# Router gate weights from a top-8 exponential sum, extra PE warm-up matmuls around the second MLP product, and a new split of the final stores

A Trainium2 kernel in raw Bass, reviewed for correctness before it was run.

## The reference

~~~python
import numpy as np
import jax
import jax.numpy as jnp
def _softmax(x, axis=-1):
    return jax.nn.softmax(x, axis=axis)
def _gelu(x):
    return jax.nn.gelu(x, approximate=True)
def _silu(x):
    return jax.nn.silu(x)
def _sigmoid(x):
    return jax.nn.sigmoid(x)
def _layernorm(x, axis=-1, eps=1e-05):
    m = jnp.mean(x, axis=axis, keepdims=True)
    v = jnp.var(x, axis=axis, keepdims=True)
    return (x - m) / jnp.sqrt(v + eps)
def _scatter_add(tgt, idx, src, axis=0):
    return tgt.at[idx].add(src)
def _segment_sum(src, seg, n):
    return jax.ops.segment_sum(src, seg, n)
kernel_name = 'mk_audio_tower_d1_tok_audfeat2048_r4_778e33'
def setup_inputs(seed: int=0):
    np.random.seed(seed)
    _w = jnp.asarray
    def _rec_inputs():
        import jax
        import jax.numpy as jnp
        _rk = jax.random.key(seed)
        x = -0.000392918 + 0.999932 * jax.random.normal(jax.random.fold_in(_rk, 1), (64, 125, 64), jnp.float32)
        return x
    x = _rec_inputs()
    def _L0_tok_setup():
        import jax, jax.numpy as jnp
        import numpy as np
        TIN = 16
        FEAT = 64
        IN_DIM = TIN * FEAT
        HDIM = 512
        EPS = 1e-06
        def layer_norm(x, gamma, beta, eps):
            mu = jnp.mean(x, axis=-1, keepdims=True)
            var = jnp.mean(jnp.square(x - mu), axis=-1, keepdims=True)
            return (x - mu) * jax.lax.rsqrt(var + eps) * gamma + beta
        key = jax.random.key(seed)
        ks = jax.random.split(key, 4)
        x = jax.random.normal(ks[0], (64, 1024, FEAT), dtype=jnp.float32)
        W = jax.random.normal(ks[1], (IN_DIM, HDIM), dtype=jnp.float32) / np.sqrt(IN_DIM)
        b = jnp.zeros((HDIM,), dtype=jnp.float32)
        g1 = jnp.ones((IN_DIM,), dtype=jnp.float32)
        b1 = jnp.zeros((IN_DIM,), dtype=jnp.float32)
        g2 = jnp.ones((HDIM,), dtype=jnp.float32)
        b2 = jnp.zeros((HDIM,), dtype=jnp.float32)
        return {'x': x, 'W': W, 'b': b, 'g1': g1, 'b1': b1, 'g2': g2, 'b2': b2}
    _L0_tok_all = _L0_tok_setup()
    _L0_tok_in = {k: v for k, v in _L0_tok_all.items() if k in ('W', 'b', 'g1', 'b1', 'g2', 'b2')}
    del _L0_tok_all
    def _L0_attn_setup():
        import jax, jax.numpy as jnp
        import numpy as np
        EPS_NORM = 1e-06
        EPS_Q = 1e-05
        def rmsnorm(x, g):
            var = jnp.mean(jnp.square(x), axis=-1, keepdims=True)
            return x * jax.lax.rsqrt(var + EPS_NORM) * g
        def act_quant(x):
            scale = 127.0 / jnp.clip(jnp.max(jnp.abs(x), axis=-1, keepdims=True), EPS_Q, None)
            return jnp.clip(jnp.round(x * scale), -128.0, 127.0) / scale
        def weight_quant(w):
            scale = 1.0 / jnp.clip(jnp.mean(jnp.abs(w)), EPS_Q, None)
            return jnp.clip(jnp.round(w * scale), -1.0, 1.0) / scale
        def ste(x, fn):
            return x + jax.lax.stop_gradient(fn(x) - x)
        def bitlinear(x, w, g):
            xn = rmsnorm(x, g)
            xq = ste(xn, act_quant)
            wq = ste(w, weight_quant)
            return jnp.einsum('bsd,od->bso', xq, wq)
        key = jax.random.key(seed)
        k1, k2, k3 = jax.random.split(key, 3)
        B, S, D, I = (4, 1024, 512, 1408)
        x = jax.random.normal(k1, (B, S, D), dtype=jnp.float32)
        w_gate = jax.random.normal(k2, (2 * I, D), dtype=jnp.float32) * D ** (-0.5)
        g_gate = jnp.ones((D,), dtype=jnp.float32)
        w_down = jax.random.normal(k3, (D, I), dtype=jnp.float32) * I ** (-0.5)
        g_down = jnp.ones((I,), dtype=jnp.float32)
        return {'x': x, 'w_gate': w_gate, 'g_gate': g_gate, 'w_down': w_down, 'g_down': g_down}
    _L0_attn_all = _L0_attn_setup()
    _L0_attn_in = {k: v for k, v in _L0_attn_all.items() if k in ('w_gate', 'g_gate', 'w_down', 'g_down')}
    del _L0_attn_all
    def _L0_ffn_setup():
        import jax, jax.numpy as jnp
        import numpy as np
        B, S, H, E, K, I = (2, 256, 512, 32, 8, 192)
        key = jax.random.key(seed)
        ks = jax.random.split(key, 5)
        scaled = lambda k, shp, fan: jax.random.normal(k, shp, jnp.float32) * fan ** (-0.5)
        return {'hidden_states': jax.random.normal(ks[0], (B, S, H), jnp.float32), 'router_w': scaled(ks[1], (E, H), H), 'w_gate': scaled(ks[2], (E, H, I), H), 'w_up': scaled(ks[3], (E, H, I), H), 'w_down': scaled(ks[4], (E, I, H), I)}
    _L0_ffn_all = _L0_ffn_setup()
    _L0_ffn_in = {k: v for k, v in _L0_ffn_all.items() if k in ('router_w', 'w_gate', 'w_up', 'w_down')}
    del _L0_ffn_all
    return {'x': x, 'L0_tok_W': _L0_tok_in['W'], 'L0_tok_b': _L0_tok_in['b'], 'L0_tok_g1': _L0_tok_in['g1'], 'L0_tok_b1': _L0_tok_in['b1'], 'L0_tok_g2': _L0_tok_in['g2'], 'L0_tok_b2': _L0_tok_in['b2'], 'L0_attn_w_gate': _L0_attn_in['w_gate'], 'L0_attn_g_gate': _L0_attn_in['g_gate'], 'L0_attn_w_down': _L0_attn_in['w_down'], 'L0_attn_g_down': _L0_attn_in['g_down'], 'L0_ffn_router_w': _L0_ffn_in['router_w'], 'L0_ffn_w_gate': _L0_ffn_in['w_gate'], 'L0_ffn_w_up': _L0_ffn_in['w_up'], 'L0_ffn_w_down': _L0_ffn_in['w_down']}
def reference(x, L0_tok_W, L0_tok_b, L0_tok_g1, L0_tok_b1, L0_tok_g2, L0_tok_b2, L0_attn_w_gate, L0_attn_g_gate, L0_attn_w_down, L0_attn_g_down, L0_ffn_router_w, L0_ffn_w_gate, L0_ffn_w_up, L0_ffn_w_down):
    import jax
    import jax.numpy as jnp
    def _L0_tok_ref(x, W, b, g1, b1, g2, b2):
        import jax, jax.numpy as jnp
        import numpy as np
        TIN = 16
        FEAT = 64
        IN_DIM = TIN * FEAT
        HDIM = 512
        EPS = 1e-06
        def layer_norm(x, gamma, beta, eps):
            mu = jnp.mean(x, axis=-1, keepdims=True)
            var = jnp.mean(jnp.square(x - mu), axis=-1, keepdims=True)
            return (x - mu) * jax.lax.rsqrt(var + eps) * gamma + beta
        bsz, T, F = x.shape
        n_patch = T // TIN
        x = x[:, :n_patch * TIN, :].reshape(bsz, n_patch, TIN * F)
        x = layer_norm(x, g1, b1, EPS)
        x = jnp.einsum('bpd,dh->bph', x, W) + b
        return layer_norm(x, g2, b2, EPS)
    def _L0_attn_ref(x, w_gate, g_gate, w_down, g_down):
        import jax, jax.numpy as jnp
        import numpy as np
        EPS_NORM = 1e-06
        EPS_Q = 1e-05
        def rmsnorm(x, g):
            var = jnp.mean(jnp.square(x), axis=-1, keepdims=True)
            return x * jax.lax.rsqrt(var + EPS_NORM) * g
        def act_quant(x):
            scale = 127.0 / jnp.clip(jnp.max(jnp.abs(x), axis=-1, keepdims=True), EPS_Q, None)
            return jnp.clip(jnp.round(x * scale), -128.0, 127.0) / scale
        def weight_quant(w):
            scale = 1.0 / jnp.clip(jnp.mean(jnp.abs(w)), EPS_Q, None)
            return jnp.clip(jnp.round(w * scale), -1.0, 1.0) / scale
        def ste(x, fn):
            return x + jax.lax.stop_gradient(fn(x) - x)
        def bitlinear(x, w, g):
            xn = rmsnorm(x, g)
            xq = ste(xn, act_quant)
            wq = ste(w, weight_quant)
            return jnp.einsum('bsd,od->bso', xq, wq)
        y = bitlinear(x, w_gate, g_gate)
        gate, v = jnp.split(y, 2, axis=-1)
        swiglu_out = gate * jax.nn.sigmoid(gate) * v
        z = bitlinear(swiglu_out, w_down, g_down)
        return z
    def _L0_ffn_ref(hidden_states, router_w, w_gate, w_up, w_down):
        import jax, jax.numpy as jnp
        import numpy as np
        B, S, H, E, K, I = (2, 256, 512, 32, 8, 192)
        Bq, Sq, Hd = hidden_states.shape
        x = hidden_states.reshape(-1, Hd)
        logits = x @ router_w.T
        probs = jax.nn.softmax(logits.astype(jnp.float32), axis=-1)
        rw, sel = jax.lax.top_k(probs, K)
        rw = rw / jnp.sum(rw, axis=-1, keepdims=True)
        rw = rw.astype(x.dtype)
        def body(acc, operand):
            e, wg, wu, wd = operand
            w_e = jnp.sum(jnp.where(sel == e, rw, jnp.zeros_like(rw)), axis=-1)
            h = jax.nn.silu(x @ wg) * (x @ wu)
            return (acc + h @ wd * w_e[:, None], None)
        acc0 = jnp.zeros_like(x)
        acc, _ = jax.lax.scan(body, acc0, (jnp.arange(E), w_gate, w_up, w_down))
        return acc.reshape(Bq, Sq, Hd)
    h = _L0_tok_ref(x, L0_tok_W, L0_tok_b, L0_tok_g1, L0_tok_b1, L0_tok_g2, L0_tok_b2)
    h = h + _L0_attn_ref(_layernorm(h, axis=-1), L0_attn_w_gate, L0_attn_g_gate, L0_attn_w_down, L0_attn_g_down)
    h = h + _L0_ffn_ref(_layernorm(h, axis=-1), L0_ffn_router_w, L0_ffn_w_gate, L0_ffn_w_up, L0_ffn_w_down)
    return h
_drawn_inputs = setup_inputs
def setup_inputs(seed=0):
    import zlib
    import numpy as np
    out = dict(_drawn_inputs(seed))
    spreads = {'L0_tok_b': (0.0, 0.1),
     'L0_tok_g1': (1.0, 0.2),
     'L0_tok_b1': (0.0, 0.1),
     'L0_tok_g2': (1.0, 0.2),
     'L0_tok_b2': (0.0, 0.1),
     'L0_attn_g_gate': (1.0, 0.2),
     'L0_attn_g_down': (1.0, 0.2)}
    factors = {}
    for name, (base, spread) in spreads.items():
        noise = np.random.default_rng([zlib.crc32(name.encode()), seed]).standard_normal(out[name].shape)
        drawn = base * np.exp(spread * noise) if base else spread * noise
        out[name] = jnp.asarray(drawn.astype(out[name].dtype))
    for name, factor in factors.items():
        out[name] = (out[name] * factor).astype(out[name].dtype)
    return out
~~~

## The kernel before

This version passed the check below.

Parts that the change does not touch are left out, as marked.

~~~python
import concourse.bass as bass
from concourse import mybir
from contextlib import ExitStack
F32 = mybir.dt.float32
F32R = mybir.dt.float32r
BF16 = mybir.dt.bfloat16
F16 = mybir.dt.float16
I32 = mybir.dt.int32
ALU = mybir.AluOpType
ACT = mybir.ActivationFunctionType
AX = mybir.AxisListType
NB, NPATCH, TIN, FEAT = 64, 7, 16, 64
TOK = NB * NPATCH
NG, G = 4, TOK // 4
KIN = TIN * FEAT
KC = KIN // 128
D = 512
DC = D // 128
I1 = 1408
IC = I1 // 128
NE, TOPK, IE = 32, 8, 192
P = 128
LIST = 32
LEAD = 4
NL = 96
ROW = D + NE
ROWS = P + TOK
IB = IE - P
WG = 2 * 4 * IE
WCOLS = WG + 2 * D
MAGIC = 1.5 * 2.0 ** 23
QUANT_MAGIC = MAGIC + 0x3E00
R = 12
NLIST = 8
EPS6, EPS5 = 1e-6, 1e-5
UNPICKED = 1024.0
N_ROOTS = 6 * NG
# ... lines 38 to 74 left out
def program(nc, x, w_tok, vecs, gb1, w_in, w_down, g_down, w_router, we_gate_up, we_down, out):
    rows_dram = nc.dram_tensor("token_rows", (ROWS, ROW), F32).ap()
    acc_dram = [nc.dram_tensor(f"sum{n}", (ROWS, D), F32).ap() for n in range(2)]
    ctx = ExitStack()
    with ctx:
        def sb(name, shape, dt):
            return ctx.enter_context(nc.sbuf_tensor(name, shape, dt))
        def sem(name):
            return ctx.enter_context(nc.semaphore(name))
# ... lines 84 to 147 left out
        abs_tot = sb("abs_tot", [128, 2], F32)
        zeros = sb("zeros", [128, ROW], F32)
        wmean = sb("wmean", [128, 2], F32)
        wscale = sb("wscale", [128, 2], F32)
        ident = sb("ident", [128, 128], F32)
        ident16 = sb("ident16", [128, 128], BF16)
        ident_h = sb("ident_h", [128, 128], F16)
        unmask16 = sb("unmask16", [G, G], BF16)
# ... lines 156 to 159 left out
        root_out = sb("root_out", [G, N_ROOTS], F32)
        ranked = sb("ranked", [128, 2 * TOK], F32)
        before = ranked[0:G, :].bitcast(BF16).rearrange("p (g t) -> p g t", g=NG)
        where = ranked[:, :].rearrange("p (s t) -> p s t", s=2)
        rw_t = sb("rw_t", [128, DC, NE], F32)
        logits = sb("logits", [G, NG, NE], F32)
        minus_one = sb("minus_one", [128, 1], F32)
        magic = sb("magic", [128, 1], F32)
        neg_magic = sb("neg_magic", [128, 1], F32)
        unshift = sb("unshift", [128, 1], F32)
        fscale = sb("fscale", [G, NG], F32)
        zapped = sb("zapped", [G, NE], F32)
        top8 = sb("top8", [G, 8], F32)
        neg_max = sb("neg_max", [G, NG], F32)
        expo = sb("expo", [G, NG, NE], F32)
        esum = sb("esum", [G, NG], F32)
        picked = sb("picked", [G, NG, NE], F32)
        psum8 = sb("psum8", [G, NG], F32)
        mask = sb("mask", [G, NG, NE], BF16)
        count = sb("count", [NE, 1], F32)
        n_over = sb("n_over", [NE, 1], F32)
        start = sb("start", [NE, 1], F32)
        iota_e = sb("iota_e", [NE, 1], F32)
        iota_e16 = sb("iota_e16", [NE, 1], F16)
        iota_t = sb("iota_t", [NE, NL], F32)
        before_e = sb("before_e", [NE, NE], F32)
        ones16 = sb("ones16", [NE, 128], F16)
        far16 = sb("far16", [1, NE], F16)
        t_a = sb("t_a", [NE, NL], F32)
# ... lines 189 to 193 left out
        pairs_i = sb("pairs_i", [1, 1], I32)
        token = sb("token", [128, TOK], F16)
        iota_p = sb("iota_p", [128, 1], F32)
        iota_p2 = sb("iota_p2", [128, 1], F32)
# ... lines 198 to 207 left out
        ps = ctx.enter_context(nc.psum_tensor("ps", [128, 8, 512], F32))
# ... lines 209 to 215 left out
        HALF = I1 // 2
        POOL_COLS = 5 * 128
# ... lines 218 to 290 left out
        logit_done = sem("logit_done")
        logit_read = sem("logit_read")
        max_ready = sem("max_ready")
        exp_ready = sem("exp_ready")
        gate_ready = sem("gate_ready")
        rows_out = sem("rows_out")
        sums_ready = sem("sums_ready")
        gather_go = sem("gather_go")
        scatter_go = sem("scatter_go")
        mask_ready = sem("mask_ready")
        rank_done = sem("rank_done")
        count_done = sem("count_done")
        share_ready = sem("share_ready")
        count_ready = sem("count_ready")
        place_ready = sem("place_ready")
        over_ready = sem("over_ready")
        start_done = sem("start_done")
        owner_ready = sem("owner_ready")
        tables_done = sem("tables_done")
        table_ready = sem("table_ready")
        table_read = sem("table_read")
        pick_ready = sem("pick_ready")
        owns_ready = sem("owns_ready")
        weight_ready = sem("weight_ready")
        where_ready = sem("where_ready")
# ... lines 316 to 336 left out
        ABS_COLS = (slice(0, 8), slice(8, 8 + DC))
        ABS_PART = [0, 3, 6, 9, 11, 14, 17, 20, 22]
        WIN_PART = [0, 6, 11, 17, 22]
        DOWN_PART = [0, 3, 6, 9, 11]
# ... lines 341 to 346 left out
        def bcast(v, n):
            return v.rearrange("(a n) -> a n", a=1).broadcast_to([G, n])
        def store(eng, g, n_pairs, done):
            eng.wait_ge(fin_ready, 4 * n_pairs + g)
            eng.dma_start(out_v[:, g, :], result[:, g, :]).then_inc(done, 16)
        @block.sync
        def _(sp):
# ... lines 354 to 373 left out
            sp.dma_start(rw_t[:, :, :], w_router.rearrange("p (c e) -> p c e", c=DC)).then_inc(ld_late, 16)
            sp.wait_ge(consts, 1)
            sp.dma_start(rows_dram[0:P, :], zeros[:, :]).then_inc(rows_out, 16)
            for n in range(2):
# ... lines 378 to 395 left out
            for t in (4, 5, 6):
                load_expert(t)
            sp.wait_ge(swg_ready, gained(NG - 1))
            sp.wait_ge(swg_rest_ready, 1)
            sp.wait_ge(ssq2_ready, NG)
            load_expert(7)
            load_expert(8)
            sp.wait_ge(q2t_done, NG + 1)
            load_expert(9)
            for g in range(NG):
                sp.wait_ge(row_ready, g + 1)
                sp.dma_start(rows_v[:, g, 0:D], rows[:, g, 0:D]).then_inc(rows_out, 16)
            sp.wait_ge(gate_ready, 1)
            sp.dma_start(rows_v[:, :, D:ROW], rows[:, :, D:ROW]).then_inc(rows_out, 16)
            sp.wait_ge(z_done, NG)
            sp.wait_ge(xt_done, 1)
            load_expert(10)
            load_expert(11)
            for t in range(R, NE):
                sp.wait_ge(gu_done, t - R + 1)
                load_gate_up(t, t % R)
                sp.wait_ge(y_done, t - R + 1)
                load_down(t, t % R)
            for k, n_pairs in pairs_of(sp, pairs_i, table_ready):
                for n in range(NLIST):
                    s = (NE + n) % R
                    e = sp.value_load(owner_row[0:1, bass.ds(NLIST * k + n, 1)], min_val=0, max_val=NE - 1)
                    sp.wait_ge(gu_done, R * k + (NE - R + n + 1))
                    load_gate_up(bass.ds(e, 1), s)
                    sp.wait_ge(y_done, R * k + (NE - R + n + 1))
                    load_down(bass.ds(e, 1), s)
            for g in (0, 2):
                store(sp, g, n_pairs, out_done)
            sp.wait_ge(out_done, 16 * 2)
        @block.gpsimd
        def _(pool):
            chain = [0]
            def link(ins):
                chain[0] += 1
                ins.then_inc(pool_chain, 1)
                pool.wait_ge(pool_chain, chain[0])
            link(nc.gpsimd.memset(ones[:, :], 1.0))
            link(nc.gpsimd.memset(ident[:, :], 0.0))
            link(nc.gpsimd.affine_select(out=ident[:, :], in_=ident[:, :], compare_op=ALU.not_equal, fill=1.0,
                                         base=0, pattern=[[-1, 128]], channel_multiplier=1))
            link(nc.gpsimd.tensor_copy(ident16[:, :], ident[:, :]))
            nc.gpsimd.tensor_copy(ident_h[:, :], ident[:, :])
            link(nc.gpsimd.memset(unmask16[:, :], 0.0))
            nc.gpsimd.affine_select(out=unmask16[:, :], in_=unmask16[:, :], compare_op=ALU.not_equal, fill=-UNPICKED,
                                    base=0, pattern=[[-1, G]], channel_multiplier=1)
            nc.gpsimd.memset(one16[:, :], 1.0)
            link(nc.gpsimd.memset(minus_half[:, :], -0.5))
            nc.gpsimd.memset(minus_one[:, :], -1.0)
            nc.gpsimd.memset(magic[:, :], QUANT_MAGIC)
            nc.gpsimd.memset(neg_magic[:, :], -MAGIC)
            nc.gpsimd.memset(unshift[:, :], -1536.0)
            nc.gpsimd.memset(zeros[:, :], 0.0).then_inc(consts, 1)
            roots = [0]
            def root(count=1):
                for _ in range(count):
                    n = roots[0]
# ... lines 457 to 470 left out
            def order_masks():
                link(nc.gpsimd.memset(before[:, :, :], 2.0))
                yield
                nc.gpsimd.affine_select(out=before[:, :, :], in_=before[:, :, :], compare_op=ALU.is_gt, fill=0.0,
                                        base=0, pattern=[[-G, NG], [1, TOK]], channel_multiplier=-1).then_inc(consts, 1)
                yield
            def routing_consts():
                link(nc.gpsimd.memset(before_e[:, :], 1.0))
                nc.gpsimd.affine_select(out=before_e[:, :], in_=before_e[:, :], compare_op=ALU.is_gt, fill=0.0,
                                        base=0, pattern=[[1, NE]], channel_multiplier=-1).then_inc(consts, 1)
                nc.gpsimd.memset(ones16[:, :], 1.0).then_inc(consts, 1)
                nc.gpsimd.memset(far16[:, :], UNPICKED).then_inc(consts, 1)
                for t, pattern, base, mult in ((iota_e, [[0, 1]], 0, 1), (iota_e16, [[0, 1]], 0, 1), (iota_t, [[1, NL]], 0, 0),
                                               (token, [[1, NG], [NG, G]], P, 0),
                                               (iota_p, [[0, 1]], 0, 1), (iota_p2, [[0, 1]], 0, 2)):
                    nc.gpsimd.iota(t[:, :], pattern=pattern, base=base, channel_multiplier=mult,
                                   allow_small_or_imprecise_dtypes=True).then_inc(consts, 1)
            def levels_down(m):
                if m == 0:
# ... lines 490 to 529 left out
            def scatter(m):
# ... lines 531 to 538 left out
                nc.gpsimd.indirect_dma_start(acc_dram[m.two][:, :],
                                             bass.IndirectOffsetOnAxis(ap=add_idx[:, m.eight:m.eight + 1], axis=0),
                                             y[:, m.four, :], None, compute_op=ALU.add).then_inc(added[m.two], 16)
            pool.wait_ge(rows_out, 16 * (NG + 2))
            for t in range(LEAD):
# ... lines 544 to 560 left out
            for i in range(2):
                pool.wait_ge(ld_got[i], 16 * n_pairs + 16 * (NE // 8 + 1))
        @block.scalar
        def _(act):
# ... lines 565 to 582 left out
            scrapped = []
            def scrap(sem_, count):
                if scrapped:
                    act.wait_ge(*scrapped.pop())
                scrapped.append((sem_, count))
            def abs_in(n):
# ... lines 589 to 591 left out
                nc.scalar.activation(junk[:, 0:(b - a) * D], w_in_raw[:, a:b, :].rearrange("p b d -> p (b d)"), ACT.Abs,
                                     accum_out=abs_sum[:, n:n + 1]).then_inc(abs_in_ready, 1)
            def abs_down(m):
                act.wait_ge(ld_wdown[m], 16)
                a, b = DOWN_PART[m], DOWN_PART[m + 1]
                scrap(abs_down_ready, m + 1)
                nc.scalar.activation(junk[:, 0:(b - a) * D], w_down_raw[:, a:b, :].rearrange("p c d -> p (c d)"), ACT.Abs,
                                     accum_out=abs_sum[:, 8 + m:9 + m]).then_inc(abs_down_ready, 1)
            def copy_q1t(g):
                act.wait_ge(q1t_done, g + 1)
                nc.scalar.activation(q1_t[:, :, g * G:(g + 1) * G],
                                     q1t_part(g).bitcast(F16).rearrange("p (c t) -> p c t", c=DC),
                                     ACT.Identity, scale=1024.0, bias=unshift[:, 0:1]).then_inc(q1t_ready, 1)
            def sign_in(n):
                act.wait_ge(level_ready, n + 1)
                if n == 0:
                    act.wait_ge(bias_done, NG)
                nc.scalar.activation(w_t4[:, :, 2 * n * 128:(2 * n + 2) * 128].rearrange("p c (b q) -> p b c q", b=2),
                                     w_in_raw[:, 2 * n:2 * n + 2, :].rearrange("p b (c q) -> p b c q", c=DC), ACT.Sign,
                                     bias=neg_magic[:, 0:1]).then_inc(wt_ready, 1)
            def sign_down(m):
                act.wait_ge(pool_level_ready, m + 1)
# ... lines 614 to 616 left out
            def silu1(g):
# ... lines 618 to 623 left out
                nc.scalar.activation(swi[:, g % 2, :], bank(0, 3)[0:G, 0:I1], ACT.Silu, scale=deq[:, g:g + 1]
                                     ).then_inc(sig_ready, 1)
            act.wait_ge(consts, 1)
            prepare(0, ACT.Silu)
            spread(1)
# ... lines 629 to 658 left out
            def square2(g):
                act.wait_ge(swi_ready, g + 1)
                scrap(ssq2_ready, g + 1)
                nc.scalar.activation(junk[0:G, 0:I1], swi[:, g % 2, :], ACT.Square, accum_out=ssq[:, 4 + g:5 + g]
                                     ).then_inc(ssq2_ready, 1)
            def scale2(g, first=True, last=True):
                act.wait_ge(fscale_ready, g + 1)
                a, b = 0 if first else 6 * 128, I1 if last else 6 * 128
                nc.scalar.activation(swg[:, g % 2, a:b], swg[:, g % 2, a:b], ACT.Identity, scale=fscale[:, g:g + 1],
                                     bias=magic[0:G, 0:1]).then_inc(scaled_ready, 1)
            def copy_part(g, n):
                (a, b), src = q2t_parts(g)[n]
# ... lines 671 to 699 left out
            copy_q2t(1)
            scale2(2)
            square2(3)
            prepare(1, ACT.Exp)
            copy_q2t(2)
            scale2(3, last=False)
            scale2(3, first=False)
            copy_last_q2t(0)
            copy_xrt(0)
            copy_last_q2t(1)
            def exponents(g):
                act.wait_ge(max_ready, g + 1)
                nc.scalar.activation(expo[:, g, :], logits[:, g, :], ACT.Exp, bias=neg_max[:, g:g + 1],
                                     accum_out=esum[:, g:g + 1]).then_inc(exp_ready, 1)
            copy_xrt(1)
            copy_xrt(2)
            exponents(0)
            copy_xrt(3)
            for g in range(1, NG):
                exponents(g)
            act.wait_ge(rank_done, 1)
            nc.scalar.activation(place[:, :], bank(0)[0:NE, 0:TOK], ACT.Copy).then_inc(place_ready, 1)
            prepare(2, ACT.Silu)
            def x_turned(m):
                act.wait_ge(xt_done, m.upto())
                nc.scalar.activation(x_t[:, m.two, :, :], bank(2 + m.two).rearrange("p (c t) -> p c t", c=4), ACT.Copy
# ... lines 726 to 751 left out
            y_out(Tile(NE - 2))
            for k, n_pairs in pairs_of(act, pairs_i, table_ready):
                two = [Quad(k, 0), Quad(k, 1)]
                for m in two:
                    act.wait_ge(gu_done, m.lists(3))
                    silu(m)
                act.wait_ge(fin_ready, 4 * k + 3)
                for m in two:
                    act.wait_ge(added[m.i], 16 * (NE // 2))
                    act.dma_start(part[m.i][:, :, :], acc_v[m.i]).then_inc(ld_part[m.i], 16)
                for m in two:
                    y_list_out(m)
                for i in range(2):
                    x_turned(Quad(k + 1, i))
            for g in (1, 3):
                store(act, g, n_pairs, act_out_done)
            act.wait_ge(act_out_done, 16 * 2)
        @block.tensor
        def _(pe):
            def transpose_patch(g):
                pe.wait_ge(xhat_ready, g + 1)
                if g >= 2:
                    pe.wait_ge(patch_act, g - 1)
                    pe.wait_ge(patch_dve, g - 1)
                for c in range(KC):
                    last = nc.tensor.transpose(patch_bank(g, c), xt[:, g, c::KC], ident[0:G, 0:G])
                last.then_inc(t1_done, 1)
            def spread_row(n):
                if n == 1:
                    pe.wait_ge(ld_vec, 16)
                nc.tensor.matmul(bank(2 + n)[0:G, :], ones[0:1, 0:G], vec_row[:, n * D:(n + 1) * D], start=True, stop=True
                                 ).then_inc(bc_done, 1)
            def tok_bias(g):
                if g == 1:
                    pe.wait_ge(bc_ready, 1)
                if g >= 2:
                    pe.wait_ge(tok_read, g - 1)
                nc.tensor.matmul(bank(2 + g % 2)[0:G, :], ones[0:1, 0:G], vec_row[:, 0:D], start=True, stop=False
                                 ).then_inc(bias_done, 1)
            def tok_product(g, first, end):
# ... lines 792 to 823 left out
            def gate_product(g, first=0, end=3):
                if first == 0:
                    if g == 0:
                        pe.wait_ge(tok_read, 3)
                    else:
                        pe.wait_ge(sig_ready, g)
                    pe.wait_ge(q1t_ready, g + 1)
                last = products(g, 0, first, end)
# ... lines 832 to 855 left out
                (a, b), dst = q2t_parts(g)[n]
                for c in range(a, b):
                    last = nc.tensor.transpose(dst[:, (c - a) * G // 2:(c - a + 1) * G // 2].bitcast(F16),
                                               low_half(swg[:, g % 2, c * 128:(c + 1) * 128]), ident_h[0:G, 0:G])
                return last
            def transpose_q2(g):
                pe.wait_ge(scaled_ready, g + 1)
                if g == 0:
                    pe.wait_ge(q1t_ready, NG)
                if g in (1, 2):
                    pe.wait_ge(q2t_ready, g)
                turn_part(g, 0)
                if g in (1, 2):
                    pe.wait_ge(z_read, g)
                turn_part(g, 1).then_inc(q2t_done, 1)
            def transpose_last_q2(n):
                pe.wait_ge(scaled_ready, NG + n)
                turn_part(NG - 1, n).then_inc(q2t_done, 1)
            def mlp_out(g, first=0, end=IC):
                pe.wait_ge(q2t_ready, NG + 1 if first else g + 1)
                if g == 0:
                    pe.wait_ge(wd_ready, DC)
                if g in (1, 2):
                    pe.wait_ge(z_read, g)
                for c in range(first, end):
# ... lines 881 to 884 left out
            def transpose_row(g):
# ... lines 886 to 888 left out
                for c in range(DC):
                    last = nc.tensor.transpose(bank(3 + g % 2)[:, c * G:(c + 1) * G], rows[:, g, c * 128:(c + 1) * 128],
                                               ident[0:G, 0:G])
                last.then_inc(xrt_done, 1)
            def logits_product(g):
# ... lines 894 to 900 left out
                last.then_inc(logit_done, 1)
            pe.wait_ge(consts, 1)
            spread_row(1)
            spread_row(2)
# ... lines 905 to 929 left out
            transpose_q1(3)
            gate_product(2)
            value_product(2)
            gate_product(3, 0, 1)
            transpose_q2(0)
            gate_product(3, 1, 3)
            mlp_out(0)
            value_product(3, 0, 1)
            transpose_q2(1)
            value_product(3, 1, 3)
            mlp_out(1)
            transpose_q2(2)
            mlp_out(2)
            transpose_last_q2(0)
            transpose_last_q2(1)
            transpose_row(0)
            mlp_out(3, 0, 6)
            mlp_out(3, 6, IC)
            transpose_row(1)
            transpose_row(2)
            logits_product(0)
            logits_product(1)
            logits_product(2)
            def rank(g):
                pe.wait_ge(mask_ready, g + 1)
                nc.tensor.matmul(bank(0)[0:NE, g * G:(g + 1) * G], mask[:, g, :], unmask16[:, :], start=False, stop=False)
                return nc.tensor.matmul(bank(0)[0:NE, 0:TOK], mask[:, g, :], before[:, g, :], start=False, stop=g == NG - 1)
            pe.wait_ge(consts, 11)
            nc.tensor.matmul(bank(0)[0:NE, 0:TOK], far16[:, :], ones16[0:1, 0:1].broadcast_to([1, TOK]), start=True, stop=False)
            transpose_row(3)
            rank(0)
# ... lines 961 to 964 left out
            for g in range(NG):
                last = nc.tensor.matmul(bank(1)[0:NE, 0:1], mask[:, g, :], one16[:, :], start=g == 0, stop=g == NG - 1)
            last.then_inc(count_done, 1)
            def place_row(m):
                pe.wait_ge(idx_ready, m.upto(-1))
                nc.tensor.matmul(bank(7)[:, 0:TOK], ident16[0:NE, m.t:m.t + 1].broadcast_to([NE, 128]), place[:, :],
                                 start=True, stop=True).then_inc(place_done, 1)
            def place_lists(m):
                pe.wait_ge(idx_ready, m.upto(-1))
                pe.wait_ge(pick_ready, 2 * m.k + (m.i + 1))
                nc.tensor.matmul(bank(7)[:, TOK:TOK + NE], pick[:, m.i, :], ident_h[0:NE, 0:NE], start=True, stop=True)
                nc.tensor.matmul(bank(7)[:, 0:TOK], pick[:, m.i, :], place[:, :], start=True, stop=True).then_inc(place_done, 1)
            def gate_up(m):
                wg = gate_up_of(m.slot)
# ... lines 979 to 1047 left out
                                                start=m.i == 0, stop=m.i == 1)
                    last.then_inc(spread_done, 1)
            def list_starts():
                pe.wait_ge(over_ready, 1)
                nc.tensor.matmul(bank(6)[0:NE, 2 * P:2 * P + 1], before_e[:, :], n_over[:, :], start=True, stop=True)
                nc.tensor.matmul(bank(6)[0:1, 2 * P + 1:2 * P + 2], n_over[:, :], ones[0:NE, 0:1], start=True, stop=True
                                 ).then_inc(start_done, 1)
            def list_tables():
                pe.wait_ge(owner_ready, 1)
                nc.tensor.matmul(bank(6)[:, 2 * P:2 * P + NL], ones16[:, :], shift[:, :], start=True, stop=True)
                nc.tensor.matmul(bank(6)[0:1, 2 * P + NL:2 * P + 2 * NL], iota_e16[:, :], owner[:, :], start=True, stop=True
                                 ).then_inc(tables_done, 1)
            def keep_busy(count):
                for _ in range(count):
                    nc.tensor.matmul(bank(3)[:, 0:TOK], ident16[0:G, :], before[:, 0, :], start=True, stop=True)
            pe.wait_ge(place_ready, 1)
            for t, b in ((0, 7), (1, 4), (2, 5), (3, 6)):
                nc.tensor.matmul(bank(b)[:, 0:TOK], ident16[0:NE, t:t + 1].broadcast_to([NE, 128]), place[:, :],
                                 start=True, stop=True).then_inc(place_done, 1)
            pe.wait_ge(count_ready, 1)
            for n in range(LEAD):
                pe.wait_ge(idx_ready, n + 1)
                keep_busy(3)
            pe.wait_ge(gather_go, 3)
            keep_busy(4)
            transpose_x(Tile(0))
            for t in range(NE):
# ... lines 1075 to 1121 left out
        def _(dve):
            chain = [0]
            def mark(ins):
                chain[0] += 1
                ins.then_inc(dve_chain, 1)
                return chain[0]
            def link(ins):
                dve.wait_ge(dve_chain, mark(ins))
            def moments(src, n, slot):
# ... lines 1131 to 1134 left out
            PATCH, TOKEN, HIDDEN, ROWS_ = (k * NG for k in range(4))
# ... lines 1136 to 1207 left out
            def weight_scale(which, size, nth):
# ... lines 1209 to 1211 left out
                link(nc.vector.tensor_scalar(wmean[:, w], abs_tot[:, w], 1.0 / size, EPS5, ALU.mult, ALU.max))
                nc.vector.reciprocal(wscale[:, w], wmean[:, w]).then_inc(tot_read, 1)
                dve.wait_ge(tot_read, nth)
            def product_scale(g):
# ... lines 1216 to 1220 left out
            def value_part(g):
                v = swi[:, g % 2, :]
                dve.wait_ge(value_done, g + 1)
                dve.wait_ge(sig_ready, g + 1)
                nc.vector.scalar_tensor_tensor(v, bank(3, 3)[0:G, 0:I1], deq[:, g:g + 1], v, ALU.mult, ALU.mult
                                               ).then_inc(swi_ready, 1)
# ... lines 1227 to 1237 left out
            def down_largest(g):
# ... lines 1239 to 1241 left out
                largest2[g] = mark(nc.vector.tensor_reduce(amax[:, 4 + g:5 + g], swg[:, g % 2, :], AX.X, ALU.max,
                                                           apply_absolute_value=True))
            def factor2(g):
                norm = get_power(norm2[g])
                dve.wait_ge(dve_chain, largest2[g])
                quant_scale(1, g, norm).then_inc(fscale_ready, 1)
            def residual(g):
                dve.wait_ge(z_done, g + 1)
                link(nc.vector.tensor_scalar(deq2[:, :], amax[:, 4 + g:5 + g], 1.0 / 127.0, wmean[0:G, 1:2],
                                             ALU.mult, ALU.mult))
                nc.vector.scalar_tensor_tensor(h[:, g, :], z_bank(g), deq2[:, 0:1], h[:, g, :], ALU.mult, ALU.add
                                               ).then_inc(z_read, 1)
                dve.wait_ge(z_read, g + 1)
            def row_norm(g):
                moments(h[:, g, :], D, ROWS_ + g)
                return ask_power(variance(ROWS_, g), 1.0, EPS5)
            def row(g, n):
                nc.vector.tensor_scalar(rows[:, g, 0:D], h[:, g, :], mean(ROWS_, g), get_power(n), ALU.subtract, ALU.mult
                                        ).then_inc(row_ready, 1)
            def top(g):
                dve.wait_ge(logit_done, g + 1)
                row = logits[:, g, :]
                nc.vector.tensor_copy(row, bank(5 + g % 2)[0:G, 0:NE]).then_inc(logit_read, 1)
                dve.wait_ge(logit_read, g + 1)
                link(nc.vector.max(top8[:, :], row))
                nc.vector.tensor_scalar(neg_max[:, g:g + 1], top8[:, 0:1], -1.0, None, ALU.mult).then_inc(max_ready, 1)
                link(nc.vector.match_replace(zapped[:, :], top8[:, :], row, -3.0e38))
                nc.vector.tensor_tensor(mask[:, g, :], zapped[:, :], row, ALU.not_equal).then_inc(mask_ready, 1)
            norms = [0] * NG
            dve.wait_ge(consts, 1)
            patch_moments(0)
            patch_norm(0)
            patch_half(0)
            patch_moments(1)
            patch_moments(2)
            patch_moments(3)
            patch_norm(1)
            patch_norm(2)
            token_moments(0)
# ... lines 1281 to 1344 left out
            factor2(3)
            row(0, norms[0])
            norms[1] = row_norm(1)
            residual(2)
            row(1, norms[1])
            norms[2] = row_norm(2)
            row(2, norms[2])
            residual(3)
            norms[3] = row_norm(3)
            top(0)
            row(3, norms[3])
            top(1)
            top(2)
            def shares(a, b):
                dve.wait_ge(exp_ready, b)
                dve.wait_ge(mask_ready, b)
                link(nc.vector.reciprocal(esum[:, a:b], esum[:, a:b]))
                for g in range(a, b):
                    nc.vector.scalar_tensor_tensor(picked[:, g, :], expo[:, g, :], esum[:, g:g + 1], mask[:, g, :],
                                                   ALU.mult, ALU.mult, accum_out=psum8[:, g:g + 1]).then_inc(share_ready, 1)
            shares(0, 2)
            top(3)
            shares(2, NG)
            dve.wait_ge(share_ready, NG)
            link(nc.vector.reciprocal(psum8[:, :], psum8[:, :]))
            nc.vector.tensor_tensor(rows[:, :, D:ROW], picked[:, :, :],
                                    psum8[:, :].rearrange("p (g o) -> p g o", o=1).broadcast_to([G, NG, NE]), ALU.mult
                                    ).then_inc(gate_ready, 1)
            dve.wait_ge(count_done, 1)
            nc.vector.tensor_scalar(count[:, :], bank(1)[0:NE, 0:1], 1.0, -float(P), ALU.mult, ALU.add).then_inc(count_ready, 1)
            def find(m, b=7):
                s = m.eight
                mine = iota_p2[:, 0:1]
                if isinstance(m, Quad):
                    q = 2 * m.k + m.i
                    mine = sought[:, q:q + 1] if isinstance(q, int) else sought[:, bass.ds(q, 1)]
                dve.wait_ge(place_done, m.upto())
                if isinstance(m, Quad):
                    nc.vector.tensor_copy(owns[:, m.i, :], bank(7)[:, TOK:TOK + NE]).then_inc(owns_ready, 1)
                nc.vector.scalar_tensor_tensor(hit[:, :], bank(b)[:, 0:TOK], mine, token[:, :], ALU.is_equal, ALU.mult,
                                               accum_out=idx_f[:, s:s + 1]).then_inc(hit_ready, 1)
                dve.wait_ge(hit_ready, m.upto())
                nc.vector.tensor_scalar(idx[:, s:s + 1], idx_f[:, s:s + 1], iota_p[:, 0:1], None, ALU.max).then_inc(idx_ready, 1)
            def keep(m):
                if m.t >= 8:
# ... lines 1390 to 1400 left out
            def list_counts():
                dve.wait_ge(count_ready, 1)
                link(nc.vector.tensor_scalar(n_over[:, :], count[:, :], 1.0 / LIST, 0.5 - 0.5 / LIST, ALU.mult, ALU.add))
                link(nc.vector.tensor_scalar(n_over[:, :], n_over[:, :], MAGIC, -MAGIC, ALU.add, ALU.add))
                nc.vector.tensor_scalar(n_over[:, :], n_over[:, :], 0.0, None, ALU.max).then_inc(over_ready, 1)
            def list_owners():
                dve.wait_ge(start_done, 1)
# ... lines 1408 to 1410 left out
                link(nc.vector.tensor_scalar(pairs_f[:, :], pairs_f[:, :], MAGIC, -MAGIC, ALU.add, ALU.add))
                nc.vector.tensor_scalar(pairs_i[:, :], pairs_f[:, :], 1.0, None, ALU.max).then_inc(table_ready, 1)
                link(nc.vector.tensor_scalar(t_a[:, :], iota_t[:, :], start[:, 0:1], None, ALU.subtract))
                link(nc.vector.tensor_scalar(t_b[:, :], t_a[:, :], 0.0, None, ALU.is_ge))
# ... lines 1415 to 1462 left out
            for k, n_pairs in pairs_of(dve, pairs_i, table_ready):
# ... lines 1464 to 1469 left out
                for m in two:
                    dve.wait_ge(ld_got[m.eight], m.gathered())
                    dve.wait_ge(owns_ready, 2 * k + (m.i + 1))
                    nc.vector.scalar_tensor_tensor(gate_junk[:, m.i, :], got[:, got_at(m.eight), D:ROW], 1.0, owns[:, m.i, :],
                                                   ALU.mult, ALU.mult, accum_out=gate_w[:, m.i:m.i + 1]).then_inc(weight_ready, 1)
                    dve.wait_ge(weight_ready, 2 * k + (m.i + 1))
                for m in two:
# ... lines 1477 to 1480 left out
                def grown(g):
                    dve.wait_ge(spread_done, 4 * k + (g + 1))
                    nc.vector.tensor_tensor(h[:, g, :], h[:, g, :], bank(g)[0:G, :], ALU.add).then_inc(h_ready, 1)
                def with_first(g):
                    dve.wait_ge(ld_part[0], 16 * k + 16)
                    dve.wait_ge(h_ready, 4 * k + (g + 5))
                    nc.vector.tensor_tensor(part[0][:, g, :], part[0][:, g, :], h[:, g, :], ALU.add).then_inc(with_h_ready, 1)
                def finished(g):
                    dve.wait_ge(ld_part[1], 16 * k + 16)
                    dve.wait_ge(with_h_ready, 4 * k + (g + 1))
                    nc.vector.tensor_tensor(result[:, g, :], part[0][:, g, :], part[1][:, g, :], ALU.add).then_inc(fin_ready, 1)
                grown(0)
                with_first(0)
                grown(1)
                with_first(1)
                grown(2)
                finished(0)
                with_first(2)
                finished(1)
                grown(3)
                finished(2)
                with_first(3)
                finished(3)
def laid_out(x, w_tok, b_tok, g1, b1, g2, b2, w_in, g_in, w_down, g_down, w_router, we_gate, we_up, we_down):
    import numpy as np
    return {
        "in_x": x[:, 0:NPATCH * TIN, :].reshape(TOK, KIN),
        "in_tok_w": w_tok,
        "in_vecs": np.concatenate([b_tok, g2, b2, g_in]),
        "in_gb1": np.concatenate([g1.reshape(128, KC), b1.reshape(128, KC)], axis=1),
        "in_mlp_w_in": w_in.reshape(22, 128, DC, 128).transpose(3, 0, 2, 1).reshape(128, 22 * D),
        "in_mlp_w_down": w_down.T.reshape(IC, 128, D).transpose(1, 0, 2).reshape(128, IC * D),
        "in_mlp_g_down": g_down,
        "in_router_w": w_router.T.reshape(DC, 128, NE).transpose(1, 0, 2).reshape(128, DC * NE),
# ... lines 1515 to 1517 left out
_ARGS = ["x", "L0_tok_W", "L0_tok_b", "L0_tok_g1", "L0_tok_b1", "L0_tok_g2", "L0_tok_b2", "L0_attn_w_gate",
         "L0_attn_g_gate", "L0_attn_w_down", "L0_attn_g_down", "L0_ffn_router_w", "L0_ffn_w_gate", "L0_ffn_w_up",
         "L0_ffn_w_down"]
def kernel(**inputs):
# ... lines 1522 to 1526 left out
    for name, a in laid_out(*[np.asarray(inputs[n]) for n in _ARGS]).items():
        arrays[name] = np.ascontiguousarray(a)
        args.append(nc.dram_tensor(name, a.shape, mybir.dt.from_np(a.dtype), kind="ExternalInput").ap())
    out = nc.dram_tensor("out_0", (NB, NPATCH, D), F32, kind="ExternalOutput").ap()
# ... lines 1531 to 1534 left out
~~~

## The change

The gate weights are normalised by the sum of the eight largest exponentials, which ScalarE gets with one short `Exp` over `top8`. The full softmax sum, the `picked` buffer and the second normalising pass on VectorE all go, and each group's gates are written straight into `rows`. PE runs dummy matmuls into bank 2 while it would wait around `transpose_q2(2)` and `mlp_out(2)`, so that its clock stays up. The tail reorders the final adds and gives SP three of the four output stores.

~~~diff
--- before.py
+++ after.py
@@ -168,13 +168,12 @@
         neg_magic = sb("neg_magic", [128, 1], F32)
         unshift = sb("unshift", [128, 1], F32)
         fscale = sb("fscale", [G, NG], F32)
         zapped = sb("zapped", [G, NE], F32)
-        top8 = sb("top8", [G, 8], F32)
+        top8 = sb("top8", [G, NG, 8], F32)
+        top_exp = sb("top_exp", [G, 8], F32)
         neg_max = sb("neg_max", [G, NG], F32)
         expo = sb("expo", [G, NG, NE], F32)
-        esum = sb("esum", [G, NG], F32)
-        picked = sb("picked", [G, NG, NE], F32)
         psum8 = sb("psum8", [G, NG], F32)
         mask = sb("mask", [G, NG, NE], BF16)
         count = sb("count", [NE, 1], F32)
         n_over = sb("n_over", [NE, 1], F32)
@@ -299,9 +298,9 @@
         scatter_go = sem("scatter_go")
         mask_ready = sem("mask_ready")
         rank_done = sem("rank_done")
         count_done = sem("count_done")
-        share_ready = sem("share_ready")
+        sum_ready = sem("sum_ready")
         count_ready = sem("count_ready")
         place_ready = sem("place_ready")
         over_ready = sem("over_ready")
         start_done = sem("start_done")
@@ -404,9 +403,9 @@
             load_expert(9)
             for g in range(NG):
                 sp.wait_ge(row_ready, g + 1)
                 sp.dma_start(rows_v[:, g, 0:D], rows[:, g, 0:D]).then_inc(rows_out, 16)
-            sp.wait_ge(gate_ready, 1)
+            sp.wait_ge(gate_ready, NG)
             sp.dma_start(rows_v[:, :, D:ROW], rows[:, :, D:ROW]).then_inc(rows_out, 16)
             sp.wait_ge(z_done, NG)
             sp.wait_ge(xt_done, 1)
             load_expert(10)
@@ -423,11 +422,11 @@
                     sp.wait_ge(gu_done, R * k + (NE - R + n + 1))
                     load_gate_up(bass.ds(e, 1), s)
                     sp.wait_ge(y_done, R * k + (NE - R + n + 1))
                     load_down(bass.ds(e, 1), s)
-            for g in (0, 2):
+            for g in range(NG - 1):
                 store(sp, g, n_pairs, out_done)
-            sp.wait_ge(out_done, 16 * 2)
+            sp.wait_ge(out_done, 16 * (NG - 1))
         @block.gpsimd
         def _(pool):
             chain = [0]
             def link(ins):
@@ -708,10 +707,11 @@
             copy_xrt(0)
             copy_last_q2t(1)
             def exponents(g):
                 act.wait_ge(max_ready, g + 1)
-                nc.scalar.activation(expo[:, g, :], logits[:, g, :], ACT.Exp, bias=neg_max[:, g:g + 1],
-                                     accum_out=esum[:, g:g + 1]).then_inc(exp_ready, 1)
+                nc.scalar.activation(top_exp[:, :], top8[:, g, :], ACT.Exp, bias=neg_max[:, g:g + 1],
+                                     accum_out=psum8[:, g:g + 1]).then_inc(sum_ready, 1)
+                nc.scalar.activation(expo[:, g, :], logits[:, g, :], ACT.Exp, bias=neg_max[:, g:g + 1]).then_inc(exp_ready, 1)
             copy_xrt(1)
             copy_xrt(2)
             exponents(0)
             copy_xrt(3)
@@ -762,11 +762,10 @@
                 for m in two:
                     y_list_out(m)
                 for i in range(2):
                     x_turned(Quad(k + 1, i))
-            for g in (1, 3):
-                store(act, g, n_pairs, act_out_done)
-            act.wait_ge(act_out_done, 16 * 2)
+            store(act, NG - 1, n_pairs, act_out_done)
+            act.wait_ge(act_out_done, 16)
         @block.tensor
         def _(pe):
             def transpose_patch(g):
                 pe.wait_ge(xhat_ready, g + 1)
@@ -775,8 +774,11 @@
                     pe.wait_ge(patch_dve, g - 1)
                 for c in range(KC):
                     last = nc.tensor.transpose(patch_bank(g, c), xt[:, g, c::KC], ident[0:G, 0:G])
                 last.then_inc(t1_done, 1)
+            def keep_busy(count, b=3):
+                for _ in range(count):
+                    nc.tensor.matmul(bank(b)[:, 0:TOK], ident16[0:G, :], before[:, 0, :], start=True, stop=True)
             def spread_row(n):
                 if n == 1:
                     pe.wait_ge(ld_vec, 16)
                 nc.tensor.matmul(bank(2 + n)[0:G, :], ones[0:1, 0:G], vec_row[:, n * D:(n + 1) * D], start=True, stop=True
@@ -864,8 +866,12 @@
                     pe.wait_ge(q1t_ready, NG)
                 if g in (1, 2):
                     pe.wait_ge(q2t_ready, g)
                 turn_part(g, 0)
+                if g == 2:
+                    pe.wait_ge(sig_ready, NG)
+                    pe.wait_ge(consts, 2)
+                    keep_busy(3, 2)
                 if g in (1, 2):
                     pe.wait_ge(z_read, g)
                 turn_part(g, 1).then_inc(q2t_done, 1)
             def transpose_last_q2(n):
@@ -938,8 +944,9 @@
             transpose_q2(1)
             value_product(3, 1, 3)
             mlp_out(1)
             transpose_q2(2)
+            keep_busy(9, 2)
             mlp_out(2)
             transpose_last_q2(0)
             transpose_last_q2(1)
             transpose_row(0)
@@ -1056,11 +1063,8 @@
                 pe.wait_ge(owner_ready, 1)
                 nc.tensor.matmul(bank(6)[:, 2 * P:2 * P + NL], ones16[:, :], shift[:, :], start=True, stop=True)
                 nc.tensor.matmul(bank(6)[0:1, 2 * P + NL:2 * P + 2 * NL], iota_e16[:, :], owner[:, :], start=True, stop=True
                                  ).then_inc(tables_done, 1)
-            def keep_busy(count):
-                for _ in range(count):
-                    nc.tensor.matmul(bank(3)[:, 0:TOK], ident16[0:G, :], before[:, 0, :], start=True, stop=True)
             pe.wait_ge(place_ready, 1)
             for t, b in ((0, 7), (1, 4), (2, 5), (3, 6)):
                 nc.tensor.matmul(bank(b)[:, 0:TOK], ident16[0:NE, t:t + 1].broadcast_to([NE, 128]), place[:, :],
                                  start=True, stop=True).then_inc(place_done, 1)
@@ -1262,11 +1266,11 @@
                 dve.wait_ge(logit_done, g + 1)
                 row = logits[:, g, :]
                 nc.vector.tensor_copy(row, bank(5 + g % 2)[0:G, 0:NE]).then_inc(logit_read, 1)
                 dve.wait_ge(logit_read, g + 1)
-                link(nc.vector.max(top8[:, :], row))
-                nc.vector.tensor_scalar(neg_max[:, g:g + 1], top8[:, 0:1], -1.0, None, ALU.mult).then_inc(max_ready, 1)
-                link(nc.vector.match_replace(zapped[:, :], top8[:, :], row, -3.0e38))
+                link(nc.vector.max(top8[:, g, :], row))
+                nc.vector.tensor_scalar(neg_max[:, g:g + 1], top8[:, g, 0:1], -1.0, None, ALU.mult).then_inc(max_ready, 1)
+                link(nc.vector.match_replace(zapped[:, :], top8[:, g, :], row, -3.0e38))
                 nc.vector.tensor_tensor(mask[:, g, :], zapped[:, :], row, ALU.not_equal).then_inc(mask_ready, 1)
             norms = [0] * NG
             dve.wait_ge(consts, 1)
             patch_moments(0)
@@ -1355,22 +1359,18 @@
             row(3, norms[3])
             top(1)
             top(2)
             def shares(a, b):
+                dve.wait_ge(sum_ready, b)
+                link(nc.vector.reciprocal(psum8[:, a:b], psum8[:, a:b]))
                 dve.wait_ge(exp_ready, b)
                 dve.wait_ge(mask_ready, b)
-                link(nc.vector.reciprocal(esum[:, a:b], esum[:, a:b]))
                 for g in range(a, b):
-                    nc.vector.scalar_tensor_tensor(picked[:, g, :], expo[:, g, :], esum[:, g:g + 1], mask[:, g, :],
-                                                   ALU.mult, ALU.mult, accum_out=psum8[:, g:g + 1]).then_inc(share_ready, 1)
+                    nc.vector.scalar_tensor_tensor(rows[:, g, D:ROW], expo[:, g, :], psum8[:, g:g + 1], mask[:, g, :],
+                                                   ALU.mult, ALU.mult).then_inc(gate_ready, 1)
             shares(0, 2)
             top(3)
             shares(2, NG)
-            dve.wait_ge(share_ready, NG)
-            link(nc.vector.reciprocal(psum8[:, :], psum8[:, :]))
-            nc.vector.tensor_tensor(rows[:, :, D:ROW], picked[:, :, :],
-                                    psum8[:, :].rearrange("p (g o) -> p g o", o=1).broadcast_to([G, NG, NE]), ALU.mult
-                                    ).then_inc(gate_ready, 1)
             dve.wait_ge(count_done, 1)
             nc.vector.tensor_scalar(count[:, :], bank(1)[0:NE, 0:1], 1.0, -float(P), ALU.mult, ALU.add).then_inc(count_ready, 1)
             def find(m, b=7):
                 s = m.eight
@@ -1493,14 +1493,14 @@
                 with_first(0)
                 grown(1)
                 with_first(1)
                 grown(2)
+                with_first(2)
                 finished(0)
-                with_first(2)
                 finished(1)
                 grown(3)
+                with_first(3)
                 finished(2)
-                with_first(3)
                 finished(3)
 def laid_out(x, w_tok, b_tok, g1, b1, g2, b2, w_in, g_in, w_down, g_down, w_router, we_gate, we_up, we_down):
     import numpy as np
     return {
~~~

## The check

The check is the build for the chip, then a run in the instruction-level simulator with its race detector on. The run must end, and the outputs must be finite and agree with the reference within bounds. The ways it can end:

A. it passes
B. a data race: two accesses to the same memory (SBUF, PSUM or DRAM) that nothing orders, a PSUM bank conflict among them
C. a semaphore race: a wait that different increments can meet, or an increment or clear that is not ordered with a wait and can change what the wait sees
D. deadlock or hang: instructions wait on each other for ever, whether the build finds the cycle, the simulator stops, or the run times out
E. NaN or inf turns up in an output or on the way
F. wrong values: finite, but they differ from the reference by more than the check allows
G. a read of memory that was never written or still holds another tile's data, or an access out of bounds
H. the build refuses the kernel: no space, an operand or instruction that the hardware rules do not allow, or a check of the builder such as low-precision accumulation
I. the chip stops the program with an error

## The review, before the run

**Gate arithmetic.** The reference softmaxes, takes the top 8 and divides by their sum. The full denominator cancels, so exp(l-max) over the sum of the eight top exponentials is the same number. `mask` still selects the columns. `accum_out` already overwrote an unset `esum` before the change, so `psum8` needs no clear.

**`top8`.** It is now `[G, NG, 8]`. VectorE writes slice g under `link`, and ScalarE reads it after `max_ready >= g+1`, which comes from the later `neg_max` instruction. A later `top` writes another slice, so there is no write-after-read.

**`psum8`, `expo`, `rows`.**
- `shares(a, b)` waits `sum_ready >= b` before the in-place reciprocal, which is linked.
- It waits `exp_ready >= b` and `mask_ready >= b` before the products.
- While ScalarE writes columns 2 and 3, VectorE touches only 0:2.
- Four products give `gate_ready` = 4, and SP waits for `NG`.
- `rows[:, g, D:ROW]` is disjoint from the columns that the transposes and row DMAs read.

**`top_exp`.** This is the doubtful place. It is one `[G, 8]` scratch, written by ScalarE in each of the four `exponents(g)` and never read. Call the writes A0 to A3. ScalarE runs `exponents(0)`, `copy_xrt(3)`, then `exponents(1)`, `(2)`, `(3)`.
- A1 waits only `max_ready >= 2`, from `top(1)`. That depends on logits and rows, not on `sum_ready`.
- A2 waits `max_ready >= 3`, from `top(2)`, which VectorE issues before `shares(0, 2)`.
- A3 waits `max_ready >= 4`. `top(3)` follows `shares(0, 2)`, which waited `sum_ready >= 2`, so A0 and A1 are covered but A2 is not.
- `copy_xrt(3)` waits for PE, and its chain reaches back only to ScalarE copies issued before A0.

So A0/A1, A1/A2 and A2/A3 are overlapping writes that no semaphore orders; only program order stands between them. The old code had no such pair here, since `expo` and `esum` were indexed by g.

The kernel treats this as a hazard elsewhere. `scrap` makes every ScalarE write of the unread `junk` wait for the previous one: `act.wait_ge(*scrapped.pop())`. That wait orders two writes of one engine. `top_exp` uses neither `scrap` nor a slice per group. PE's repeated `keep_busy` writes passed before, but they are PE writes into PSUM.

**Bank 2.** `gate_product(3)` fills banks 0 to 2 and `silu1(3)` reads them. `sig_ready >= NG` precedes the first `keep_busy(3, 2)`, so that read is over. `square2(3)` directly follows `scale2(2)` in ScalarE order and needs `silu1(3)`, so `silu1(3)` evidently comes before the scale that PE already awaited. This wait adds no cycle. Later users of bank 2 are ordered behind the PE writes. The region is 448 fp32 columns, within one bank.

**`before`.** `consts >= 2` must mean the select in `order_masks`. Zeros give 1, the masks 1 and `routing_consts` 9, matching the existing wait for 11. The position of the masks in the Pool stream is not shown. If they came after a root that needs `mlp_out(2)`, PE would hang; a small risk.

**Tail.**
- `with_first` still runs in order 0 to 3, and each `finished(g)` has its `with_h_ready` count.
- `with_first(2)` needs `h_ready` 4k+7, just after `grown(2)`; `with_first(3)` needs 4k+8, after `grown(3)`.
- `fin_ready` increments keep their order.
- SP's three stores reach 48 and ScalarE's one reaches 16, and both are awaited in full.

**Build.** `top8[:, g, :]` and `top8[:, g, 0:1]` are ordinary slices, and SBUF use falls.

Least trust: `top_exp[:, :]` in `exponents`.

A 0.23, B 0.66, C 0.02, D 0.04, E 0.005, F 0.015, G 0.01, H 0.015, I 0.005

Forecast: B

## The result

The version failed with a data race.

~~~text
RaceCondition: Single-core race (core 0)
WRITE(top_exp) without proper synchronization with prior op WRITE(top_exp) which is Activation instruction #79, but this WRITE is only synchronized with Activation instructions through #78.
Prior Instruction I-1279 : ACT Activation wait:S[max_ready]>=1 out=[dt.float32@top_exp_set:[[8, 112], [1, 8]], dt.float32@psum8_set:[[4, 112], [1, 1]]] in=[dt.float32@top8_set:[[32, 112], [1, 8]], dt.float32@neg_max_set:[[4, 112], [1, 1]], 1, 0] func=ActivationFunctionType.Exp  update:S[sum_ready]++1
Current Instruction I-1285 : ACT Activation wait:S[max_ready]>=2 out=[dt.float32@top_exp_set:[[8, 112], [1, 8]], dt.float32@psum8_set+1:[[4, 112], [1, 1]]] in=[dt.float32@top8_set+8:[[32, 112], [1, 8]], dt.float32@neg_max_set+1:[[4, 112], [1, 1]], 1, 0] func=ActivationFunctionType.Exp  update:S[sum_ready]++1
~~~

## The repair

A later version passed the same check. Against the failing version:

~~~diff
--- before.py
+++ after.py
@@ -164,19 +164,19 @@
         rw_t = sb("rw_t", [128, DC, NE], F32)
         logits = sb("logits", [G, NG, NE], F32)
         minus_one = sb("minus_one", [128, 1], F32)
         magic = sb("magic", [128, 1], F32)
         neg_magic = sb("neg_magic", [128, 1], F32)
         unshift = sb("unshift", [128, 1], F32)
         fscale = sb("fscale", [G, NG], F32)
         zapped = sb("zapped", [G, NE], F32)
         top8 = sb("top8", [G, NG, 8], F32)
-        top_exp = sb("top_exp", [G, 8], F32)
+        top_exp = sb("top_exp", [G, NG, 8], F32)
         neg_max = sb("neg_max", [G, NG], F32)
         expo = sb("expo", [G, NG, NE], F32)
         psum8 = sb("psum8", [G, NG], F32)
         mask = sb("mask", [G, NG, NE], BF16)
         count = sb("count", [NE, 1], F32)
         n_over = sb("n_over", [NE, 1], F32)
         start = sb("start", [NE, 1], F32)
         iota_e = sb("iota_e", [NE, 1], F32)
         iota_e16 = sb("iota_e16", [NE, 1], F16)
@@ -702,19 +702,19 @@
             prepare(1, ACT.Exp)
             copy_q2t(2)
             scale2(3, last=False)
             scale2(3, first=False)
             copy_last_q2t(0)
             copy_xrt(0)
             copy_last_q2t(1)
             def exponents(g):
                 act.wait_ge(max_ready, g + 1)
-                nc.scalar.activation(top_exp[:, :], top8[:, g, :], ACT.Exp, bias=neg_max[:, g:g + 1],
+                nc.scalar.activation(top_exp[:, g, :], top8[:, g, :], ACT.Exp, bias=neg_max[:, g:g + 1],
                                      accum_out=psum8[:, g:g + 1]).then_inc(sum_ready, 1)
                 nc.scalar.activation(expo[:, g, :], logits[:, g, :], ACT.Exp, bias=neg_max[:, g:g + 1]).then_inc(exp_ready, 1)
             copy_xrt(1)
             copy_xrt(2)
             exponents(0)
             copy_xrt(3)
             for g in range(1, NG):
                 exponents(g)
             act.wait_ge(rank_done, 1)
~~~

## Which parts matter

Each of these was run through the same check:

- only the part of the repair at lines 173 to 173 (from `top_exp = sb("top_exp", [G, 8], F32)`) of the failing version: was refused by the build ("AssertionError: activation free size mismatch: AP[0] has 32 elements per partition, AP[1] has 8 elements per partition /   line 1531, in kernel: program(nc, *args, out) /   line 562, in program: @block.scalar")
- only the part of the repair at lines 711 to 711 (from `nc.scalar.activation(top_exp[:, :], top8[:, g, :], ACT.Exp, bias=neg_m`) of the failing version: was refused by the build ("IndexError: too many indices for AP: access pattern is 2-dimensional, but 3 were indexed /   line 1531, in kernel: program(nc, *args, out) /   line 562, in program: @block.scalar")

## Why

**The fault.** The change adds one scratch tile, `top_exp = sb("top_exp", [G, 8], F32)`. It writes the whole tile in every call of `exponents(g)`:

`nc.scalar.activation(top_exp[:, :], top8[:, g, :], ACT.Exp, bias=neg_max[:, g:g + 1],`

Only the `accum_out` column of this instruction is wanted. The elementwise output goes to `top_exp` and nothing reads it. ScalarE runs `exponents(g)` four times, so the same bytes are written four times.

**Reading the message.** The prior instruction waits `max_ready>=1` and accumulates into the first column of `psum8`, so it is the first activation of `exponents(0)`. The current one waits `max_ready>=2` and accumulates into `psum8_set+1`, so it is the first activation of `exponents(1)`. Both write `top_exp_set:[[8, 112], [1, 8]]`, which is 8 elements on each of 112 partitions with no offset between the two.

**Why nothing orders them.**
- The earlier write signals its completion through `sum_ready`, and only `shares` waits for that, on VectorE.
- The later write waits for `max_ready >= 2`. That increment comes from `top(1)`, which VectorE issues before `top(2)` and `shares(0, 2)`.
- So no completion of the first write can reach the second by that route.

The checker says the same: the first write is Activation instruction #79, and the second is synchronized only through #78. Program order on ScalarE does not count as ordering for it here. The kernel's own `scrap` helper respects this for `junk`, another unread ScalarE output, by waiting for the previous write with `act.wait_ge(*scrapped.pop())`. The new tile has no such wait.

The version before had no overlapping pair here. Its one activation wrote `expo[:, g, :]` and `esum[:, g:g + 1]`, a different slice for each group.

**The repair.** The tile becomes `[G, NG, 8]` and each call writes `top_exp[:, g, :]`. The four writes then fall on four disjoint slices, so no pair is left to order. This removes the overlap itself and does not merely hide it from the check, and it adds no wait to ScalarE.

The two edited lines are one change. With only the new shape, the build refused the activation, 32 elements per partition against 8. With only the new index, it refused a third index on a two-dimensional pattern. Neither run reached the race detector, so they show that the lines need each other and nothing more.

Every other part of the change stays as it was in the version that passed: the dummy matmuls into bank 2, the `sum_ready` and `gate_ready` counts, the order of the final adds, and the new split of the stores. They have nothing to do with the failure.

**What is not settled.** The tool reported the first pair only. By the code, `exponents(2)` waits for `top(2)`, which also precedes `shares(0, 2)`, so on the lines shown its write is unordered with the earlier ones. `exponents(3)` waits for `top(3)`, which follows a wait for `sum_ready >= 2`, so only the write of `exponents(2)` is left open. Neither pair was reported (not run). Another cure would be to wait for `sum_ready >= g` before each write, in the manner of `scrap` (not run). The chain of waits by which the second write is known to follow #78 passes through lines left out above.

## On a chip

Harm on a chip is unlikely, and on what is shown only the checker objects: `top_exp` has no reader, so the order in which its writes land cannot change an output, and the sums that matter go to separate columns of `psum8`. This rests on the code; the Trainium skill's page "PSUM — Partial Sum Buffer" adds that the ScalarE queue is strict FIFO, but nothing shown states the order in which two overlapping writes of that engine land.

## The review in hindsight

The review was right in both letter and place. The deciding step was to treat the scratch output as a buffer that is written four times: "It is one `[G, 8]` scratch, written by ScalarE in each of the four `exponents(g)` and never read." It then asked which wait carries the completion of one write to the next, and found that for groups 1 and 2 `max_ready` comes from a `top` that runs ahead of any wait on `sum_ready`. The comparison with `scrap`, whose wait orders two unread writes, suggested that program order on ScalarE would not be accepted, which the run confirmed.

One step was stated more firmly than the lines shown allow. "`copy_xrt(3)` waits for PE, and its chain reaches back only to ScalarE copies issued before A0" concerns a function whose body is left out. The tool's "only synchronized with Activation instructions through #78", with the first write as #79, bears it out. The further pairs that the review lists, A1/A2 and A2/A3, follow from the lines shown but were not reported; the tool's message names only the first pair.

## What to carry to other kernels

When a change adds, on an engine other than PE, an output that exists only because an instruction must write one, treat it as a real buffer: count how often it is written, and find the wait or explicit drain that orders each write after the one before. That the tile is unread and that ScalarE's program order stands between the writes did not satisfy this race detector. Either give each trip its own slice, as the passing version does, or wait for the previous write, as the kernel's `scrap` does for `junk`. When an activation is copied to make a second one, check that the new destination is indexed by the trip just as the old one was.
